# A change to a kernel

A Trainium2 kernel in raw Bass. Each change is traced through the code before it is run; then its result is given, and at the end why.

## The kernel

This version passes the check below. Parts that the changes do not touch are left out, as marked.

~~~python
from contextlib import ExitStack
import concourse.bass as bass
from concourse import mybir
ALU = mybir.AluOpType
ACT = mybir.ActivationFunctionType
F32 = mybir.dt.float32
BF16 = mybir.dt.bfloat16
I32 = mybir.dt.int32
U32 = mybir.dt.uint32
X = mybir.AxisListType.X
P = 128
MASKED_L0 = -1.0e22
MASKED_L1 = -1.0e30
EPS = 1e-5
LN_EXP_SET = "natural_log_exp_and_others"
EXP_SET = "exp_and_others"
NO_TOKEN = 1 << 20
def flamingo_gated_blocks(nc, a, out):
    B, S, D = a["x"].shape
    HEADS = 16
    HD = D // HEADS
    E0, F0, _ = a["L0_ffn_TW1"].shape
    FC = F0 // P
    RO = P // E0
    E1, _, F1X2 = a["L1_ffn_gate_up_proj"].shape
    F1 = F1X2 // 2
    C1 = F1 // P
    assert S == P and D == P and B == 8 and HD * HEADS == D
    SCALE = float(D) ** -0.5
    HG = 4
    HB = HD + 1
    VAL_STEP = P + HB
    UB = HEADS // HG
    UNITS = UB * B
    TILES = B * S // P + E1 - 1
    MAX_INNER = (TILES - 2) // 4
    MIN_INNER = 2
    LOADED = 4 * MAX_INNER + 5
    ROW = D + 1
    RECORD = ROW + D
    ctx = ExitStack()
    with ctx:
        def sb(name, shape, dt=F32):
            return ctx.enter_context(nc.sbuf_tensor(name, shape, dt))
        def ps(name, n=1):
            return ctx.enter_context(nc.psum_tensor(name, [P, 512 * n], F32))
        score_banks = [ps(f"bank{i}") for i in range(3)]
        pair_T = ps("pair_T", 2)
        bank = score_banks + [pair_T[:, 0:512], pair_T[:, 512:1024]] + [ps(f"bank{i}") for i in range(5, 8)]
        sorted_rows = nc.dram_tensor("sorted_rows", (LOADED * P, RECORD), F32, kind="Internal").ap()
        x = sb("x", [P, B, D])
        c = sb("c", [P, B, D])
        early = sb("early", [P, 35, P])
        mask_i = early[:, 0:8, :].bitcast(I32)
        pad_i = early[:, 8:16, :].bitcast(I32)
        w_raw = early[:, 16:35, :]
        mW2T = early[:, 0:32, :].rearrange("p (b c) (q r) -> p b c q r", b=B, r=RO)
        w_t = sb("w_t", [P, 19, P])
        WO, GW1, WK, WV, W1, W2, WQ, WG, WU, WD = 0, 1, 2, 3, 4, 8, 12, 13, 15, 17
        w_small = sb("w_small", [P, 2, P])
        gate2T = sb("gate2T", [P, E0])
        routerT = sb("routerT", [P, E1])
        b_out = sb("b_out", [P, D])
# ... lines 64 to 69 left out
        b_1 = sb("b_1", [P, FC])
        b_g2 = sb("b_g2", [E0, 1])
        tb1 = sb("tb1", [E0, F0])
        tb2 = sb("tb2", [E0 + 1, D])
        tw1 = sb("tw1", [P, F0 // RO, D])
        tw2 = sb("tw2", [P, D // RO, F0])
        gate_up = sb("gate_up", [P, E1, 2 * F1])
        down = sb("down", [P, E1, C1, D])
        ident = sb("ident", [P, P])
        ident_b = sb("ident_b", [P, P], BF16)
        before = sb("before", [P, P], BF16)
        ones_b = sb("ones_b", [P, P], BF16)
        head_of = sb("head_of", [P, HEADS])
        quad_of = sb("quad_of", [P, HG])
        same_row = sb("same_row", [P, RO])
        spread = sb("spread", [E0, P])
        eps = sb("eps", [P, 1])
        minus_half = sb("minus_half", [P, 1])
        empty_row = sb("empty_row", [P, RECORD])
        expert_no = sb("expert_no", [P, E1])
        expert_low = sb("expert_low", [P, E1])
# ... lines 91 to 117 left out
        h_sum = sb("h_sum", [P, B])
        gT = sb("gT", [E0, B])
        g_rows = sb("g_rows", [E0 + 1, B, P])
        g_col = sb("g_col", [P, B])
        g_mix = sb("g_mix", [P, B, RO])
        mb1 = sb("mb1", [P, FC, B])
        uT = tw1[:, :, :].rearrange("p (b c) t -> p b c t", b=B)
        q1T = [sb(f"q1T{i}", [P, P]) for i in range(2)]
        p1 = c
# ... lines 127 to 139 left out
        end_tile = sb("end_tile", [P, E1])
        tmp_te = sb("tmp_te", [P, LOADED, E1])
        tile_expert_f = sb("tile_expert_f", [P, LOADED])
        tile_expert = sb("tile_expert", [P, LOADED], I32)
        inner_i = sb("inner_i", [P, 1], I32)
        slot_i = sb("slot_i", [P, B], I32)
        x_rows = sb("x_rows", [P, B, RECORD])
        sharedT = tw1[:, 0:C1 * B, :].rearrange("p (c b) t -> p c b t", b=B)
        silu_sh = [tw1[:, 16 + 4 * i:20 + 4 * i, :].rearrange("p c t -> p (c t)") for i in range(4)]
        tail = tw2[:, :, :].rearrange("p q (c t) -> p (q c) t", t=P)
        xs_T = [tail[:, i, :] for i in range(2)]
        silu_g = [tail[:, 2 + 2 * i:4 + 2 * i, :].rearrange("p c t -> p (c t)") for i in range(2)]
        act_T = [tail[:, 6 + 2 * i:8 + 2 * i, :] for i in range(2)]
        y_out = [tail[:, 10 + i, :] for i in range(4)]
        w_tile = [tail[:, 14 + 4 * i:18 + 4 * i, :] for i in range(2)]
        sorted_in = early[:, :, :].rearrange("p c t -> p (c t)")[:, 0:LOADED * ROW].rearrange("p (t r) -> p t r", r=ROW)
        LOADS = [(0, 2), (2, 5), (5, LOADED)]
        acc_in = keys2
        ACC_LOADS = [(0, 2), (2, 6), (6, LOADED)]
        OUT_BANKS = (7, 2, 3, 6)
        SHARED = [(0, 0, 0, 1), (1, 0, 2, 3), (0, 1, 4, 5), (1, 1, 0, 1)]
        xs_in = [sb(f"xs_in{i}", [P, D]) for i in range(2)]
        token_of = [sb(f"token_of{i}", [P, 1], I32) for i in range(4)]
        names = """gates_loaded x_loaded0 x_loaded1 x_loaded2 c_loaded0 c_loaded1 c_loaded2 mask_loaded0 mask_loaded1 mask_turned0 mask_turned1 w_loaded small_loaded tw1_loaded tw2_loaded experts_loaded
            vector_step scalar_step pool_step
            ident_made consts_bf16 consts_made eps_made empty_made heads_made spread_made tanh_made
            bq_scaled wout_scaled x_plus_bout vh_scaled pad_copied pad_made mask_made
            var_ready rstd_ready rstd1_ready xn_written rows_T rows_T_out_v rows_T_out_s
            pre_ready pre_out_v pre_out_s keys_made vals_made
            scores max_made probs_made probs_T probs_T_out heads_out heads_T_out heads_back o_normed o_T o_T_out
            projected x1_made xn2_made xn2_T xn2_T_out gate_hidden gate_summed
            gate_out g_made g_spread g_mixed mb1_made g_rows_made mixed mixed_out hidden gelu_made ffn_out x2_made
            var3_ready rstd3_ready xn3_made xn3_T xn3_T_out q_ready q_out scores1 max1_made probs1 rden1_made probs1_T probs1_T_out
            attn1 x3_made var4_ready rstd4_ready xn4_made xn4_T xn4_T_out
            logits logit_max_made exp_made score_made one_hot_made ranks slots_made tiles_made rows_scaled rows_filled rows_sorted
            acc_loaded0 acc_loaded1 acc_loaded2
            shared_hidden shared_silu shared_act shared_out acc_made
            tiles_loaded0 tiles_loaded1 tiles_loaded2 tile_copied w_copied tile_T tile_T_out tile_gate tile_up tile_silu tile_act
            tile_y y_ready last_scattered fours_scattered scatter_begun y_scattered0 y_scattered1 y_scattered2 y_scattered3""".split()
        sem = {n: ctx.enter_context(nc.semaphore(n)) for n in names}
        y_scattered = [sem[f"y_scattered{i}"] for i in range(4)]
        block = ctx.enter_context(nc.Block())
        def as_row(v):
            return v.rearrange("(a d) -> a d", a=1)
        def as_col(v):
            return v.rearrange("(d a) -> d a", a=1)
        def vals_data(i):
            return vals[i][:, :].rearrange("p (g x) -> p g x", x=VAL_STEP)[:, :, 0:P].rearrange("p g (h e) -> p g h e", e=32)
        def vals_window(i, g, h):
            at = (g // 2) * 2 * VAL_STEP + (g % 2) * P + 32 * h
            return vals[i][:, at:at + 32]
        def heads_in(i):
            return bank[i][:, 0:2 * P].rearrange("p (k h e) -> p k h e", k=2, e=32)[:, :, :, 0:2 * HB].rearrange(
                "p k h (j e) -> p k j h e", e=HB)
        def in_bank(i, n=4):
            return bank[i][:, 0:n * P].rearrange("p (b t) -> p b t", t=P)
        PAIRS = UNITS // 2
        END = PAIRS + 5
        GROUPS = [(-1, "cT", 0, 3, "s"), (-1, "cT", 1, 4, "s"), (-1, "xn", 0, 1, "v"),
# ... lines 199 to 202 left out
                  (PAIRS + 3, "w", 4, 2, "s"), (PAIRS + 3, "w", 5, 0, "s")]
        PARTS = [(0, 1), (1, 4), (4, 8)]
        W_GROUPS = [(0, 2), (2, 4), (4, 8), (8, 12), (12, 16), (16, 19)]
        def group(what, j):
            return [g[1:3] for g in GROUPS].index((what, j))
        def pre_emptied(what, j):
            n = group(what, j)
            e = GROUPS[n][4]
            return sem["pre_out_" + e], sum(g[4] == e for g in GROUPS[:n + 1])
        def groups_at(s, engine=None):
            return [(n, *g[1:]) for n, g in enumerate(GROUPS) if g[0] == s and engine in (None, g[4])]
        def chain_row(p, offset):
            b, r = divmod(p - offset, 2)
            return b if r == 0 and 0 <= b < B else None
        HEADS_AT, BACK_AT, OUT_AT, GATE_AT = 3, 4, 5, 6
        def score_bank(u):
            return 6 if u == 3 else u % 3 if u < 3 else (u - 1) % 3
        STEPS = END
        @block.sync
        def _(sp):
            def load(dst, src, s, **kw):
                sp.dma_start(dst, src, **kw).then_inc(sem[s], 16)
            def load_x(i):
                rows = slice(*PARTS[i])
                load(x[:, rows, :], a["x"][rows].rearrange("b s d -> s b d"), f"x_loaded{i}")
            def load_mask(h):
                rows = slice(4 * h, 4 * h + 4)
                load(mask_i[:, rows, :], a["mask_Bx1xSxS2_ik1"][rows].rearrange("b o s k -> s (b o) k"),
                     f"mask_loaded{h}")
            load_x(0)
            load_mask(0)
            load_x(1)
            load_x(2)
            load_mask(1)
            for slot, name in ((WO, "L0_xattn_w_out"), (GW1, "L0_ffn_gate_w1"), (WK, "L1_xattn_Wk_w"),
                               (WV, "L1_xattn_Wv_w"), (WQ, "L1_xattn_Wq_w")):
                load(w_raw[:, slot, :], a[name], "w_loaded")
            for slot, name, n in ((W1, "L0_ffn_W1", FC), (WG, "L1_ffn_w_gate", C1), (WU, "L1_ffn_w_up", C1)):
                load(w_raw[:, slot:slot + n, :], a[name].rearrange("(c f) h -> f c h", c=n), "w_loaded")
            load(w_raw[:, W2:W2 + FC, :], a["L0_ffn_W2"].rearrange("h (c f) -> h c f", c=FC), "w_loaded")
            load(w_raw[:, WD:WD + C1, :], a["L1_ffn_w_down"].rearrange("h (c f) -> h c f", c=C1), "w_loaded")
            load(w_small[0:E0, 0, :], a["L0_ffn_gate_w2"], "w_loaded")
            load(w_small[0:E1, 1, :], a["L1_ffn_w_router"], "w_loaded")
            load(b_out[:], as_row(a["L0_xattn_b_out"]).partition_broadcast(P), "small_loaded")
            load(b_v[:], as_row(a["L1_xattn_Wv_b"]).partition_broadcast(P), "small_loaded")
            for dst, name in ((b_g1, "L0_ffn_gate_b1"), (b_q, "L1_xattn_Wq_b"), (b_k, "L1_xattn_Wk_b"),
                              (b_g2, "L0_ffn_gate_b2")):
                load(dst[:], as_col(a[name]), "small_loaded")
            load(b_1[:], a["L0_ffn_b1"].rearrange("(c f) -> f c", c=FC), "small_loaded", allow_slow_non_contiguous=True)
            load(tb1[:], a["L0_ffn_Tb1"], "small_loaded")
            load(tb2[0:E0, :], a["L0_ffn_Tb2"], "small_loaded")
            load(tb2[E0:E0 + 1, :], as_row(a["L0_ffn_b2"]), "small_loaded")
            load(pad_i, a["mask_BxS2_if1"].rearrange("(o b) k -> o b k", o=1).partition_broadcast(P), "small_loaded")
            sp.wait_ge(sem["mask_made"], 2)
            load(mask_next[32:P, 4:8, :], mask_b[0:P - 32, 4:8, :], "mask_turned1")
            load(mask_next[0:32, 4:8, :], mask_b[P - 32:P, 4:8, :], "mask_turned1")
            for e in range(E0):
                load(tw1[RO * e:RO * e + RO, :, :], a["L0_ffn_TW1"][e].rearrange("(q r) h -> r q h", r=RO), "tw1_loaded")
            for e in range(E0):
                load(tw2[RO * e:RO * e + RO, :, :], a["L0_ffn_TW2"][e].rearrange("(q r) f -> r q f", r=RO), "tw2_loaded")
            load(gate_up[:], a["L1_ffn_gate_up_proj"].rearrange("e h f -> h e f"), "experts_loaded")
            load(down[:], a["L1_ffn_down_proj"].rearrange("e (c f) h -> f e c h", c=C1), "experts_loaded")
            sp.wait_ge(sem["empty_made"], 3)
            load(sorted_rows.rearrange("(t p) r -> p t r", p=P),
                 empty_row[:, :].unsqueeze(1).to_broadcast([P, LOADED, RECORD]), "rows_filled")
            sp.wait_ge(sem["rows_sorted"], 16 * B)
            for i in range(len(LOADS)):
                lo, hi = LOADS[i]
                load(sorted_in[:, lo:hi, :], sorted_rows[lo * P:hi * P, 0:ROW].rearrange("(t p) r -> p t r", p=P),
                     f"tiles_loaded{i}")
                lo, hi = ACC_LOADS[i]
                load(acc_in[:, lo:hi, :], sorted_rows[lo * P:hi * P, ROW:RECORD].rearrange("(t p) d -> p t d", p=P),
                     f"acc_loaded{i}")
            sp.wait_ge(sem["tiles_made"], 1)
            inner = sp.value_load(inner_i[0:1, 0:1], min_val=MIN_INNER, max_val=MAX_INNER)
            for slot in y_scattered:
                sp.wait_ge(slot, 16 * inner + 16)
            sp.sem_inc(sem["fours_scattered"], 1)
            sp.wait_ge(sem["last_scattered"], 16)
        @block.gpsimd
        def _(pool):
            steps = [0]
            def step(i):
                steps[0] += 1
                i.then_inc(sem["pool_step"], 1)
                pool.wait_ge(sem["pool_step"], steps[0])
# ... lines 289 to 301 left out
            def make_vals(b):
                if b >= 2:
                    pool.wait_ge(sem["heads_out"], UB * (b - 1))
                pool.tensor_copy(vals_data(b % 2)[:, :, :, 0:HD], c[:, b, :].rearrange("p (g h d) -> p g h d", h=HG, d=HD)
                                 ).then_inc(sem["vals_made"], 1)
            def make_keys(b):
                pool.wait_ge(*pre_emptied("cT", 1 + b // 4))
                if b >= 2:
                    pool.wait_ge(sem["scores"], UB * (b - 1))
                pool.tensor_tensor(keys[b % 2], cT[:, b:b + 1, :].to_broadcast([P, HG, P]),
                                   quad_of[:, :].unsqueeze(2).to_broadcast([P, HG, P]), ALU.mult
                                   ).then_inc(sem["keys_made"], 1)
            def make_rstd(b):
                pool.wait_ge(sem["var_ready"], b + 4)
                step(pool.tensor_tensor(var_ln[:, b:b + 1], mv[:, 1, b, 1:2], eps[:], ALU.add))
                pool.tensor_tensor(rstd[:, 1, b:b + 1], var_ln[:, b:b + 1], minus_half[:], ALU.pow
                                   ).then_inc(sem["rstd1_ready"], 1)
            def first_rstd(i):
                lo, hi = PARTS[i]
                pool.wait_ge(sem["var_ready"], i + 1)
                step(pool.tensor_tensor(var_ln[:, lo:hi], mv[:, 0, lo:hi, 1], eps[:, :].to_broadcast([P, hi - lo]), ALU.add))
                pool.tensor_tensor(rstd[:, 0, lo:hi], var_ln[:, lo:hi], minus_half[:, :].to_broadcast([P, hi - lo]), ALU.pow
                                   ).then_inc(sem["rstd_ready"], 1)
            first_rstd(0)
            pool.wait_ge(sem["c_loaded0"], 16)
            make_vals(0)
            first_rstd(1)
            pool.wait_ge(sem["heads_made"], 1)
            make_keys(1)
            pool.wait_ge(sem["c_loaded1"], 16)
            make_vals(1)
            pool.wait_ge(sem["mask_loaded1"], 16)
            pool.wait_ge(sem["mask_made"], 1)
            pool.tensor_scalar(mask_b[:, 4:8, :], mask_i[:, 4:8, :], 0.0, MASKED_L0, ALU.is_equal, ALU.mult
# ... lines 336 to 338 left out
            pool.wait_ge(sem["tanh_made"], 1)
            pool.wait_ge(sem["small_loaded"], 11 * 16)
            step(pool.tensor_scalar(b_out[:], b_out[:], tgate[:, 0:1], None, ALU.mult))
            pool.tensor_scalar(b_q[:], b_q[:], SCALE, None, ALU.mult).then_inc(sem["bq_scaled"], 1)
            pool.wait_ge(sem["xn_written"], B)
            pool.tensor_tensor(x[:], x[:], b_out[:, :].unsqueeze(1).to_broadcast([P, B, D]), ALU.add
                               ).then_inc(sem["x_plus_bout"], 1)
            make_vals(2)
# ... lines 347 to 361 left out
            pool.iota(expert_low[:], [[1, E1]], base=-E1, channel_multiplier=0,
                      allow_small_or_imprecise_dtypes=True).then_inc(sem["consts_made"], 1)
            pool.iota(tile_no[:], [[1, LOADED]], base=0, channel_multiplier=0,
                      allow_small_or_imprecise_dtypes=True).then_inc(sem["consts_made"], 1)
            pool.tensor_scalar(pad_f[:], pad_i, 0.0, MASKED_L1, ALU.is_equal, ALU.mult).then_inc(sem["pad_copied"], 1)
# ... lines 367 to 370 left out
            make_rstd(1)
            pool.wait_ge(sem["c_loaded2"], 16)
            make_vals(4)
            pool.memset(empty_row[:, 0:D], 0.0).then_inc(sem["empty_made"], 1)
            pool.memset(empty_row[:, ROW:RECORD], 0.0).then_inc(sem["empty_made"], 1)
            pool.iota(empty_row[:, D:ROW].bitcast(I32), [[0, 1]], base=NO_TOKEN, channel_multiplier=0
                      ).then_inc(sem["empty_made"], 1)
            pool.iota(x_rows[:, :, D:ROW].bitcast(I32), [[P, B], [0, 1]], base=0, channel_multiplier=1
                      ).then_inc(sem["consts_made"], 1)
            for b in range(5, B):
                make_keys(b)
                make_rstd(b - 3)
                make_vals(b)
            for b in range(B - 3, B):
                make_rstd(b)
            pool.wait_ge(*pre_emptied("v", 1))
            pool.tensor_scalar(vh[:], vh[:], tgate[:, 1:2], None, ALU.mult).then_inc(sem["vh_scaled"], 1)
            pool.wait_ge(sem["g_made"], 1)
            pool.wait_ge(sem["consts_made"], 3)
            pool.tensor_copy(g_rows[0:E0, :, :], gT[:, :].unsqueeze(2).to_broadcast([E0, B, P])
                             ).then_inc(sem["g_rows_made"], 1)
            pool.wait_ge(sem["slots_made"], 1)
            pool.wait_ge(sem["rows_filled"], 16)
            for b in range(B):
                pool.wait_ge(sem["rows_scaled"], b + 1)
                pool.wait_ge(sem["acc_made"], b + 1)
                pool.indirect_dma_start(
                    out=sorted_rows, in_=x_rows[:, b, :], in_offset=None,
                    out_offset=bass.IndirectOffsetOnAxis(ap=slot_i[:, b:b + 1].bitcast(U32), axis=0)
                ).then_inc(sem["rows_sorted"], 16)
            pool.wait_ge(sem["tiles_made"], 1)
            inner = pool.value_load(inner_i[0:1, 0:1], min_val=MIN_INNER, max_val=MAX_INNER)
            def scatter_rows(k, t, done=None):
                pool.wait_ge(sem["y_ready"], 2 * t + 2)
                pool.sem_inc(sem["scatter_begun"], 1)
                pool.indirect_dma_start(
                    out=out.rearrange("b s d -> (b s) d"), in_=y_out[k], in_offset=None, bounds_check=B * S - 1,
                    oob_is_err=False,
                    out_offset=bass.IndirectOffsetOnAxis(ap=token_of[k][:, 0:1].bitcast(U32), axis=0)
                ).then_inc(done or y_scattered[k], 16)
            for k in range(4):
# ... lines 412 to 417 left out
        def _(act):
            A = nc.scalar.activation
            steps = [0]
            def step(i):
                steps[0] += 1
                i.then_inc(sem["scalar_step"], 1)
                act.wait_ge(sem["scalar_step"], steps[0])
            def inv_std(n, rows, done):
                step(A(var_ln[:, rows], mv[:, n, rows, 1], ACT.Ln, bias=eps[:, 0:1]))
                A(rstd[:, n, rows], var_ln[:, rows], ACT.Exp, scale=-0.5).then_inc(sem[done], 1)
            for i, (lo, hi) in enumerate(PARTS):
                act.dma_start(c[:, lo:hi, :], a["ctx_1024"][lo:hi].rearrange("b s d -> s b d")).then_inc(sem[f"c_loaded{i}"], 16)
            act.dma_start(gates[:, 0:2], as_row(a["g_xattn"]).partition_broadcast(P)).then_inc(sem["gates_loaded"], 16)
            act.dma_start(gates[:, 2:4], as_row(a["g_ffn"]).partition_broadcast(P)).then_inc(sem["gates_loaded"], 16)
            nc.scalar.preload_act_table_set(EXP_SET)
            def empty_groups(s):
                for n, what, j, at, e in groups_at(s, "s"):
                    act.wait_ge(sem["pre_ready"], n + 1)
                    if what == "k":
                        act.wait_ge(sem["small_loaded"], 11 * 16)
                        i = A(kT[:, 4 * j:4 * j + 4, :], in_bank(at), ACT.Identity, bias=b_k[:, 0:1])
                    elif what == "cT":
                        lo, hi = PARTS[j]
                        if j == 0:
                            act.wait_ge(sem["keys_made"], 1)
# ... lines 443 to 449 left out
            act.wait_ge(sem["mask_made"], 1)
            act.dma_start(mask_next[32:P, 0:4, :], mask_b[0:P - 32, 0:4, :]).then_inc(sem["mask_turned0"], 16)
            act.dma_start(mask_next[0:32, 0:4, :], mask_b[P - 32:P, 0:4, :]).then_inc(sem["mask_turned0"], 16)
            def exps(u):
                act.wait_ge(sem["max_made"], u + 1)
                if u >= 4:
                    act.wait_ge(sem["probs_T"], u - 3)
                for h in range(HG):
                    i = A(probs[u % 4][:, h, :], bank[score_bank(u)][:, h * P:(h + 1) * P], ACT.Exp, bias=neg_max[:, u, h:h + 1])
                i.then_inc(sem["probs_made"], 1)
            for p in range(STEPS):
# ... lines 461 to 484 left out
                if p == 0:
                    act.wait_ge(sem["gates_loaded"], 32)
                    A(tgate[:], gates[:], ACT.Tanh).then_inc(sem["tanh_made"], 1)
                empty_groups(p)
            act.wait_ge(sem["gate_out"], 1)
            A(gT[:], bank[2][0:E0, 0:B], ACT.Identity, scale=1.0 / S, bias=b_g2[:, 0:1]).then_inc(sem["g_made"], 1)
            nc.scalar.preload_act_table_set("gelu_apprx_tanh_and_others")
            act.wait_ge(sem["mb1_made"], 1)
# ... lines 493 to 499 left out
            for s in range(B + 6):
# ... lines 501 to 529 left out
                if 6 <= s:
                    b = s - 6
                    act.wait_ge(sem["xn4_T"], b + 1)
                    A(xnT[:, b, :], bank[7][:, 0:P], ACT.Copy).then_inc(sem["xn4_T_out"], 1)
            act.wait_ge(sem["logit_max_made"], 1)
            A(score[:], logit_max[:], ACT.Exp, scale=-1.0).then_inc(sem["exp_made"], 1)
            def shared_silu(i):
                act.wait_ge(sem["shared_hidden"], 2 * i + 1)
                A(silu_sh[i], bank[SHARED[i][2]][:], ACT.Silu).then_inc(sem["shared_silu"], 1)
            def scale_rows(lo, hi):
                for b in range(lo, hi):
                    A(x_rows[:, b, 0:D], xn[:, b, :], ACT.Copy, scale=score[:, b:b + 1]).then_inc(sem["rows_scaled"], 1)
            shared_silu(0)
            shared_silu(1)
            act.wait_ge(sem["score_made"], 1)
            scale_rows(0, 4)
            shared_silu(2)
            scale_rows(4, B)
            shared_silu(3)
            act.wait_ge(sem["tiles_made"], 1)
            inner = act.value_load(inner_i[0:1, 0:1], min_val=MIN_INNER, max_val=MAX_INNER)
            def tile_T_out(k, t):
                act.wait_ge(sem["tile_T"], t + 1)
                A(xs_T[k % 2], bank[k % 2][:, 0:P], ACT.Copy).then_inc(sem["tile_T_out"], 1)
            def w_copy(k, t, e):
                if t is not None:
                    act.wait_ge(sem["tile_up"], t - 1)
                A(w_tile[k % 2].rearrange("p c f -> p (c f)"),
                  gate_up[:, bass.ds(e, 1), :].rearrange("p a f -> p (a f)"), ACT.Copy).then_inc(sem["w_copied"], 1)
            def tile_silu(k, t):
                act.wait_ge(sem["tile_gate"], t + 1)
                A(silu_g[k % 2], bank[2 + k % 2][:, 0:F1], ACT.Silu).then_inc(sem["tile_silu"], 1)
            def experts_of(t, n):
                _, e = nc.values_load_multi_w_load_instructions(
                    tile_expert[0:1, bass.ds(t, n)], engines=(mybir.EngineType.Activation,), min_val=0, max_val=E1 - 1,
                    skip_runtime_bounds_check_because="a count, and clamped to the last expert where it is computed")
                return e
            def four(i, n=4):
                e = experts_of(4 * i + 3, n)
                for k in range(n):
                    t = 4 * i + k
                    w_copy(k + 3, t + 3, e[k])
                    tile_T_out(k + 3, t + 3)
                    tile_silu(k + 2, t + 2)
            act.wait_ge(sem["experts_loaded"], 32)
            e = experts_of(0, 3)
            w_copy(0, None, e[0])
            w_copy(1, None, e[1])
            tile_T_out(0, 0)
            tile_T_out(1, 1)
            tile_silu(0, 0)
            w_copy(2, 2, e[2])
            tile_T_out(2, 2)
            tile_silu(1, 1)
            four(0)
            with act.Fori(1, inner) as i:
                four(i)
            four(inner, 2)
            tile_silu(0, 4 * inner + 4)
        @block.vector
        def _(v):
            steps = [0]
            def step(i):
                steps[0] += 1
                i.then_inc(sem["vector_step"], 1)
                v.wait_ge(sem["vector_step"], steps[0])
            def row_stats(n, b):
                step(v.bn_stats(stats[:, b, :], x[:, b, :]))
                return v.bn_aggr(mv[:, n, b, :], stats[:, b, :])
            def normed(n, b, done):
                v.tensor_scalar(xn[:, b, :], x[:, b, :], mv[:, n, b, 0:1], rstd[:, n, b:b + 1],
                                ALU.subtract, ALU.mult).then_inc(sem[done], 1)
            v.wait_ge(sem["ident_made"], 1)
            step(v.tensor_reduce(head_of[:], ident[:, :].rearrange("p (h d) -> p h d", d=HD), X, ALU.add))
            v.tensor_reduce(quad_of[:], head_of[:, :].rearrange("p (g h) -> p h g", h=HG), X, ALU.add
                            ).then_inc(sem["heads_made"], 1)
            v.tensor_reduce(same_row[:], ident[:, :].rearrange("p (e r) -> p r e", r=RO), X, ALU.add
                            ).then_inc(sem["vector_step"], 1)
            step(v.tensor_copy(spread[:, :].rearrange("p (e r) -> p e r", r=RO),
                               ident[0:E0, 0:E0].unsqueeze(2).to_broadcast([E0, E0, RO])))
            steps[0] += 1
            v.wait_ge(sem["vector_step"], steps[0])
            def first_stats(j):
                v.wait_ge(sem[f"x_loaded{j}"], 16)
                for b in range(*PARTS[j]):
                    i = v.bn_stats(stats[:, b, :], x[:, b, :])
                step(i)
                for b in range(*PARTS[j]):
                    i = v.bn_aggr(mv[:, 0, b, :], stats[:, b, :])
                i.then_inc(sem["var_ready"], 1)
            def make_mask():
                v.wait_ge(sem["mask_loaded0"], 16)
                v.tensor_scalar(mask_b[:, 0:4, :], mask_i[:, 0:4, :], 0.0, MASKED_L0, ALU.is_equal, ALU.mult
                                ).then_inc(sem["mask_made"], 1)
            def first_normed(j):
                v.wait_ge(sem["rstd_ready"], j + 1)
                for b in range(*PARTS[j]):
                    normed(0, b, "xn_written")
            def empty_groups(s):
                for n, what, j, at, e in groups_at(s, "v"):
# ... lines 630 to 634 left out
                    elif what == "k":
                        v.wait_ge(sem["small_loaded"], 11 * 16)
                        i = v.tensor_scalar(kT[:, rows, :], in_bank(at), b_k[:, 0:1], None, ALU.add)
                    elif what == "v":
                        v.wait_ge(sem["small_loaded"], 11 * 16)
                        i = v.tensor_tensor(vh[:, rows, :], in_bank(at), b_v[:, :].unsqueeze(1).to_broadcast([P, 4, D]),
                                            ALU.add)
# ... lines 642 to 651 left out
            v.tensor_tensor(keys[0], bank[3][:, 0:P].unsqueeze(1).to_broadcast([P, HG, P]),
                            quad_of[:, :].unsqueeze(2).to_broadcast([P, HG, P]), ALU.mult).then_inc(sem["keys_made"], 1)
            first_normed(0)
            make_mask()
# ... lines 656 to 704 left out
            v.tensor_tensor(g_mix[:], g_col[:, :].unsqueeze(2).to_broadcast([P, B, RO]),
                            same_row[:, :].unsqueeze(1).to_broadcast([P, B, RO]), ALU.mult).then_inc(sem["g_mixed"], 1)
            v.wait_ge(sem["g_spread"], 2)
            v.tensor_tensor(mb1[:], bank[7][:, 0:FC * B].rearrange("p (c b) -> p c b", b=B),
                            b_1[:, :].unsqueeze(2).to_broadcast([P, FC, B]), ALU.add).then_inc(sem["mb1_made"], 1)
            w1_rows = w_t[:, W1:W1 + FC, :].rearrange("p c (q r) -> p (c q) r", r=RO)
            for m in range(16):
# ... lines 712 to 722 left out
            for s in range(B + 6):
# ... lines 724 to 753 left out
                if 4 <= s < B + 4:
                    b = s - 4
                    v.wait_ge(sem["x3_made"], b + 1)
                    row_stats(3, b).then_inc(sem["var4_ready"], 1)
            v.wait_ge(sem["logits"], 1)
            v.wait_ge(sem["consts_made"], 8)
            logits = bank[7][:, P:P + B * E1].rearrange("p (b e) -> p b e", e=E1)
            experts = expert_no[:, :].unsqueeze(1).to_broadcast([P, B, E1])
            v.tensor_reduce(logit_max[:], logits, X, ALU.max).then_inc(sem["logit_max_made"], 1)
            v.wait_ge(sem["logit_max_made"], 1)
            step(v.tensor_tensor(tmp_be[:], logits, logit_max[:, :].unsqueeze(2).to_broadcast([P, B, E1]), ALU.is_equal))
            step(v.scalar_tensor_tensor(out=tmp_be[:], in0=tmp_be[:], scalar=-float(E1), in1=experts, op0=ALU.mult, op1=ALU.add))
            step(v.tensor_reduce(choice[:], tmp_be[:], X, ALU.min))
            choices = choice[:, :].unsqueeze(2).to_broadcast([P, B, E1])
            numbers = expert_low[:, :].unsqueeze(1).to_broadcast([P, B, E1])
            v.tensor_tensor(one_hot_b[:], numbers, choices, ALU.is_equal).then_inc(sem["one_hot_made"], 1)
            v.tensor_tensor(one_hot[:], numbers, choices, ALU.is_equal).then_inc(sem["vector_step"], 1)
            steps[0] += 1
            v.wait_ge(sem["exp_made"], 1)
            step(v.tensor_scalar(score[:], score[:], 1.0, None, ALU.add))
            v.reciprocal(score[:], score[:]).then_inc(sem["score_made"], 1)
            def shared_act(i):
                f, h, gate_bank, up_bank = SHARED[i]
                v.wait_ge(sem["shared_hidden"], 2 * i + 2)
                v.wait_ge(sem["shared_silu"], i + 1)
                v.tensor_tensor(sharedT[:, f, 4 * h:4 * h + 4, :].rearrange("p b t -> p (b t)"),
                                bank[up_bank][:], silu_sh[i], ALU.mult).then_inc(sem["shared_act"], 1)
            def add_shared(b):
                v.wait_ge(sem["shared_out"], b + 1)
                v.scalar_tensor_tensor(out=x_rows[:, b, ROW:RECORD], in0=bank[OUT_BANKS[b % 4]][:, 0:P],
                                       scalar=tgate[:, 3:4], in1=x[:, b, :], op0=ALU.mult, op1=ALU.add
                                       ).then_inc(sem["acc_made"], 1)
            shared_act(0)
            v.wait_ge(sem["ranks"], 1)
            step(v.tensor_scalar(tiles_i[:], bank[6][:, 256:256 + E1], float(P - 1), None, ALU.add))
            step(v.tensor_scalar(tiles_i[:], tiles_i[:], 7, None, ALU.logical_shift_right))
# ... lines 790 to 796 left out
            with nc.allow_low_precision("whole numbers"):
                v.tensor_reduce(slot_i[:], tmp_be[:], X, ALU.add).then_inc(sem["slots_made"], 1)
            for b in range(4):
                add_shared(b)
# ... lines 801 to 809 left out
            step(v.tensor_scalar(inner_i[:], end_tile[:, E1 - 1:E1], -2.0, float(4 * MIN_INNER), ALU.add, ALU.max))
            v.tensor_scalar(inner_i[:], inner_i[:], 2, None, ALU.logical_shift_right).then_inc(sem["tiles_made"], 1)
            v.wait_ge(sem["tiles_made"], 1)
            inner = v.value_load(inner_i[0:1, 0:1], min_val=MIN_INNER, max_val=MAX_INNER)
            def tile_copy(k, t, first=False):
                if not first:
                    v.wait_ge(sem["tile_T"], t - 1)
                v.tensor_copy(xs_in[k % 2][:], sorted_in[:, bass.ds(t, 1), 0:D].rearrange("p a d -> p (a d)")
                              ).then_inc(sem["tile_copied"], 1)
            def tile_act(k, t):
                v.wait_ge(sem["tile_silu"], t + 1)
                v.wait_ge(sem["tile_up"], t + 1)
                v.tensor_tensor(act_T[k % 2].rearrange("p c t -> p (c t)"), bank[4 + k % 2][:, 0:F1], silu_g[k % 2],
                                ALU.mult).then_inc(sem["tile_act"], 1)
            def y_scaled(k, t, scattered):
                if scattered is not None:
                    v.wait_ge(y_scattered[k], scattered)
                v.tensor_copy(token_of[k][:], sorted_in[:, bass.ds(t, 1), D:ROW].rearrange("p a d -> p (a d)").bitcast(I32)).then_inc(sem["y_ready"], 1)
                v.wait_ge(sem["tile_y"], t + 1)
                v.scalar_tensor_tensor(out=y_out[k], in0=bank[6 + k % 2][:, 0:P], scalar=tgate[:, 3:4],
                                       in1=acc_in[:, bass.ds(t, 1), :].rearrange("p a d -> p (a d)"),
                                       op0=ALU.mult, op1=ALU.add).then_inc(sem["y_ready"], 1)
# ... lines 832 to 858 left out
        def _(pe):
            mm = pe.matmul
            def transpose(to, rows):
                n = rows.shape[0]
                return pe.transpose(to, rows, ident[0:n, 0:n])
            def col(i, n=1):
                return slice(i * P, (i + n) * P)
            BUSY = {("cT", 0): 6, ("cT", 1): 1, ("xn", 0): 3}
            def keep_busy(n):
                for _ in range(n):
                    mm(bank[2][:, 0:P], ident[:], ident[:], start=True, stop=True)
            def run_groups(s):
                for n, what, j, at, e in groups_at(s):
# ... lines 872 to 889 left out
                    elif what == "w":
                        pe.wait_ge(sem["w_loaded"], 12 * 16)
                        lo, hi = W_GROUPS[j]
                        for m in range(hi - lo):
# ... lines 894 to 909 left out
            def scores(p):
                b = p // 2
                if p == B:
                    pe.wait_ge(*pre_emptied("xn", 2))
                    pe.wait_ge(sem["mask_turned1"], 32)
                if p == 2:
                    pe.wait_ge(*pre_emptied("xn", 1))
                    pe.wait_ge(sem["mask_turned0"], 32)
                for u in (2 * p, 2 * p + 1):
                    if u >= 4:
# ... lines 920 to 934 left out
            def probs_transposed(q):
                if q == 0:
                    pe.wait_ge(*pre_emptied("cT", 1))
                else:
                    pe.wait_ge(sem["probs_T_out"], q)
                for u in (2 * q, 2 * q + 1):
                    pe.wait_ge(sem["probs_made"], u + 1)
                    for h in range(HG):
                        n = transpose(bank[3 + u % 2][:, col(h)], probs[u % 4][:, h, :])
                    n.then_inc(sem["probs_T"], 1)
# ... lines 945 to 991 left out
                    mm(bank[7][:, col(1)], oT[:], w_t[:, WO, :], start=True, stop=True).then_inc(sem["projected"], 1)
                b = chain_row(p, GATE_AT)
                if b is not None:
                    pe.wait_ge(sem["xn2_T_out"], b + 1)
                    mm(bank[7][:, col(1)], w_t[:, GW1, :], xnT[:, b, :], start=True, stop=True).then_inc(sem["gate_hidden"], 1)
                if 2 <= p < PAIRS + 2:
                    values(p - 2)
                run_groups(p)
            pe.wait_ge(*pre_emptied("w", 3))
            pe.wait_ge(sem["gate_summed"], B)
            mm(bank[2][0:E0, 0:B], gate2T[:], h_sum[:], start=True, stop=True).then_inc(sem["gate_out"], 1)
            pe.wait_ge(sem["g_made"], 1)
            mm(bank[2][:, 16:16 + B], spread[:], gT[:], start=True, stop=True).then_inc(sem["g_spread"], 1)
            for f in range(FC):
                n = mm(bank[7][:, f * B:(f + 1) * B], tb1[:, col(f)], gT[:], start=True, stop=True)
            n.then_inc(sem["g_spread"], 1)
            pe.wait_ge(*pre_emptied("w", 3))
            pe.wait_ge(sem["g_mixed"], 1)
            pe.wait_ge(sem["tw1_loaded"], 16 * E0)
            pe.wait_ge(sem["tw2_loaded"], 16 * E0)
            def mix(m):
                if m >= 4:
                    pe.wait_ge(sem["mixed_out"], m - 3)
                for j in range(4):
                    f, h = divmod(m - 8, 2)
                    w = tw1[:, 4 * m + j, :] if m < 8 else tw2[:, 4 * h + j, col(f)]
                    n = mm(bank[3 + m % 4][:, col(j)], w, g_mix[:], start=True, stop=True)
                n.then_inc(sem["mixed"], 1)
            for m in range(10):
                mix(m)
            pe.wait_ge(*pre_emptied("w", 5))
            pe.wait_ge(sem["mixed_out"], 8)
            for b in range(B):
                if b >= 2:
                    pe.wait_ge(sem["gelu_made"], b - 1)
                for f in range(FC):
                    n = mm(bank[b % 2][:, col(f)], mW1T[:, b, :, :].rearrange("p q r -> p (q r)")[:, col(f)],
                           xnT[:, b, :], start=True, stop=True)
# ... lines 1030 to 1036 left out
            def shared_part(w, h, at):
                mm(bank[at][:], w_t[:, w, :], xnT[:, 4 * h:4 * h + 4, :], start=True, stop=True
                   ).then_inc(sem["shared_hidden"], 1)
            for s in range(B + 8):
# ... lines 1041 to 1048 left out
                if 8 <= s:
# ... lines 1050 to 1052 left out
                    if b == B - 1:
                        n.then_inc(sem["logits"], 1)
                if 4 <= s < B + 4:
                    b = s - 4
# ... lines 1057 to 1092 left out
            def shared(i):
                f, h, gate_bank, up_bank = SHARED[i]
                for w, at in ((WG, gate_bank), (WU, up_bank)):
                    shared_part(w + f, h, at)
            pe.wait_ge(sem["q_out"], B)
            shared_part(WG + 1, 0, 2)
            pe.wait_ge(sem["one_hot_made"], 1)
            pe.wait_ge(sem["consts_bf16"], 3)
            mm(bank[6][:, P:P + B * E1], before[:], one_hot_b[:], start=True, stop=False, skip_group_check=True)
            for b in range(B - 1):
                mm(bank[6][:, P + (b + 1) * E1:P + B * E1], ones_b[:],
                   one_hot_b[:, b:b + 1, :].to_broadcast([P, B - 1 - b, E1]), start=False, stop=(b == B - 2),
                   skip_group_check=True)
            for b in range(B):
                n = mm(bank[6][:, 256:256 + E1], ones_b[:], one_hot_b[:, b, :], start=False, stop=(b == B - 1),
                       skip_group_check=True)
            n.then_inc(sem["ranks"], 1)
            def shared_down(h):
                for b in range(4 * h, 4 * h + 4):
                    if b == 3:
                        pe.wait_ge(sem["slots_made"], 1)
                    if b >= 4:
                        pe.wait_ge(sem["acc_made"], b - 3)
                    for f in range(C1):
                        n = mm(bank[OUT_BANKS[b % 4]][:, 0:P], sharedT[:, f, b, :], w_t[:, WD + f, :],
                               start=(f == 0), stop=(f == C1 - 1))
                    n.then_inc(sem["shared_out"], 1)
            shared_part(WU + 1, 0, 3)
            shared(2)
            pe.wait_ge(sem["shared_act"], 2)
            shared_down(0)
            shared(3)
            pe.wait_ge(sem["shared_act"], 4)
            shared_down(1)
            for _ in range(9):
                mm(bank[0][:], ident[:], w_t[:, WG:WG + 4, :], start=True, stop=True)
            pe.wait_ge(sem["experts_loaded"], 32)
            pe.wait_ge(sem["acc_made"], B)
            pe.wait_ge(sem["tiles_made"], 1)
            inner = pe.value_load(inner_i[0:1, 0:1], min_val=MIN_INNER, max_val=MAX_INNER)
            def experts_of(t, n):
                _, e = nc.values_load_multi_w_load_instructions(
                    tile_expert[0:1, bass.ds(t, n)], engines=(mybir.EngineType.PE,), min_val=0, max_val=E1 - 1,
                    skip_runtime_bounds_check_because="a count, and clamped to the last expert where it is computed")
                return e
            def tile_transpose(k, t):
                pe.wait_ge(sem["tile_copied"], t + 1)
                transpose(bank[k % 2][:, 0:P], xs_in[k % 2][:]).then_inc(sem["tile_T"], 1)
            def tile_hidden(k, t):
                pe.wait_ge(sem["tile_T_out"], t + 1)
                pe.wait_ge(sem["w_copied"], t + 1)
                for at, half, done in ((2, 0, "tile_gate"), (4, C1, "tile_up")):
                    for f in range(C1):
                        n = mm(bank[at + k % 2][:, col(f)], w_tile[k % 2][:, half + f, :], xs_T[k % 2], start=True, stop=True)
                    n.then_inc(sem[done], 1)
            def tile_down(k, t, e, first=False):
                pe.wait_ge(sem["tile_act"], t + 1)
                if not first:
                    pe.wait_ge(sem["y_ready"], 2 * t)
                for f in range(C1):
                    n = mm(bank[6 + k % 2][:, 0:P], act_T[k % 2][:, f, :],
                           down[:, bass.ds(e, 1), f, :].rearrange("p a h -> p (a h)"), start=(f == 0), stop=(f == C1 - 1))
                n.then_inc(sem["tile_y"], 1)
            tile_transpose(0, 0)
# ... lines 1157 to 1160 left out
            def four(i, first=False, last=False):
                e = experts_of(4 * i, 5 if last else 4)
                for k in range(4):
                    t = 4 * i + k
                    tile_down(k, t, e[k], first and k == 0)
                    if not last or k < 2:
                        tile_transpose(k + 3, t + 3)
                    if not last or k < 3:
                        tile_hidden(k + 2, t + 2)
                if last:
                    tile_down(0, t + 1, e[4])
# ... lines 1172 to 1175 left out
_INS = ['x', 'ctx_1024', 'mask_Bx1xSxS2_ik1', 'mask_BxS2_if1', 'g_xattn', 'g_ffn', 'L0_xattn_w_out', 'L0_xattn_b_out',
        'L0_ffn_gate_w1', 'L0_ffn_gate_b1', 'L0_ffn_gate_w2', 'L0_ffn_gate_b2', 'L0_ffn_W1', 'L0_ffn_b1', 'L0_ffn_W2',
        'L0_ffn_b2', 'L0_ffn_TW1', 'L0_ffn_Tb1', 'L0_ffn_TW2', 'L0_ffn_Tb2', 'L1_xattn_Wq_w', 'L1_xattn_Wq_b',
        'L1_xattn_Wk_w', 'L1_xattn_Wk_b', 'L1_xattn_Wv_w', 'L1_xattn_Wv_b', 'L1_ffn_w_router', 'L1_ffn_gate_up_proj',
        'L1_ffn_down_proj', 'L1_ffn_w_gate', 'L1_ffn_w_up', 'L1_ffn_w_down']
def kernel(**inputs):
# ... lines 1182 to 1187 left out
    for name in _INS:
        arr = _np.ascontiguousarray(inputs[name])
        arrays[f"in_{name}"] = arr
        args[name] = nc.dram_tensor(f"in_{name}", arr.shape, _mybir.dt.from_np(arr.dtype), kind="ExternalInput").ap()
    out = nc.dram_tensor("out_x", inputs["x"].shape, _mybir.dt.float32, kind="ExternalOutput").ap()
# ... lines 1193 to 1196 left out
~~~

## The check

Each version is built for the chip and then run in the instruction-level simulator with its race detector on. The run must end, and the outputs must be finite and agree with the reference within bounds. A version can fail by a data race, a semaphore race, a deadlock, NaN or inf, wrong values, a read of memory that it has not written, or a refusal by the build. The simulator fills memory that was never written with NaN and refuses most reads of bytes that still belong to an earlier tile. The race detector takes semaphore waits and drains, with what follows from them, as order. Queue order serves between TensorE's matmuls and transposes, except in the row-tile case below; on another engine it does not order a compute instruction's write after an earlier compute instruction's read, whatever the distance. It also counts as data races, when nothing orders them, two engines on one PSUM bank and 32-partition quadrant, reads included; two matmuls from different row tiles of one tiling mode into one bank and quadrant; and two Pool instructions in which different Q7 cores both read or both write the same 16 partitions, the cores being counted from each operand's start partition. A wait on an engine's compute instruction covers its earlier compute instructions. Most reads of SBUF or PSUM bytes last written under another tensor's name are refused, padding included.

## Change 1, to the kernel above

~~~diff
--- before.py
+++ after.py
@@ -36,6 +36,7 @@
     MAX_INNER = (TILES - 2) // 4
     MIN_INNER = 2
     LOADED = 4 * MAX_INNER + 5
+    FILLS = (LOADED + 3) // 4
     ROW = D + 1
     RECORD = ROW + D
     ctx = ExitStack()
@@ -256,15 +257,28 @@
             sp.wait_ge(sem["mask_made"], 2)
             load(mask_next[32:P, 4:8, :], mask_b[0:P - 32, 4:8, :], "mask_turned1")
             load(mask_next[0:32, 4:8, :], mask_b[P - 32:P, 4:8, :], "mask_turned1")
+            def in_flight(s, begun, most=3):
+                if begun >= most:
+                    sp.wait_ge(sem[s], 16 * (begun - most + 1))
             for e in range(E0):
+                in_flight("tw1_loaded", e)
                 load(tw1[RO * e:RO * e + RO, :, :], a["L0_ffn_TW1"][e].rearrange("(q r) h -> r q h", r=RO), "tw1_loaded")
             for e in range(E0):
+                in_flight("tw2_loaded", e)
                 load(tw2[RO * e:RO * e + RO, :, :], a["L0_ffn_TW2"][e].rearrange("(q r) f -> r q f", r=RO), "tw2_loaded")
-            load(gate_up[:], a["L1_ffn_gate_up_proj"].rearrange("e h f -> h e f"), "experts_loaded")
-            load(down[:], a["L1_ffn_down_proj"].rearrange("e (c f) h -> f e c h", c=C1), "experts_loaded")
+            for e in range(E1):
+                in_flight("experts_loaded", e)
+                load(gate_up[:, e, :], a["L1_ffn_gate_up_proj"][e], "experts_loaded")
+            for e in range(0, E1, 2):
+                in_flight("experts_loaded", E1 + e // 2)
+                load(down[:, e:e + 2, :, :], a["L1_ffn_down_proj"][e:e + 2].rearrange("e (c f) h -> f e c h", c=C1),
+                     "experts_loaded")
             sp.wait_ge(sem["empty_made"], 3)
-            load(sorted_rows.rearrange("(t p) r -> p t r", p=P),
-                 empty_row[:, :].unsqueeze(1).to_broadcast([P, LOADED, RECORD]), "rows_filled")
+            for n in range(FILLS):
+                in_flight("rows_filled", n)
+                lo, hi = 4 * n, min(4 * n + 4, LOADED)
+                load(sorted_rows[lo * P:hi * P, :].rearrange("(t p) r -> p t r", p=P),
+                     empty_row[:, :].unsqueeze(1).to_broadcast([P, hi - lo, RECORD]), "rows_filled")
             sp.wait_ge(sem["rows_sorted"], 16 * B)
             for i in range(len(LOADS)):
                 lo, hi = LOADS[i]
@@ -390,7 +404,7 @@
             pool.tensor_copy(g_rows[0:E0, :, :], gT[:, :].unsqueeze(2).to_broadcast([E0, B, P])
                              ).then_inc(sem["g_rows_made"], 1)
             pool.wait_ge(sem["slots_made"], 1)
-            pool.wait_ge(sem["rows_filled"], 16)
+            pool.wait_ge(sem["rows_filled"], 16 * FILLS)
             for b in range(B):
                 pool.wait_ge(sem["rows_scaled"], b + 1)
                 pool.wait_ge(sem["acc_made"], b + 1)
@@ -571,7 +585,7 @@
                     w_copy(k + 3, t + 3, e[k])
                     tile_T_out(k + 3, t + 3)
                     tile_silu(k + 2, t + 2)
-            act.wait_ge(sem["experts_loaded"], 32)
+            act.wait_ge(sem["experts_loaded"], 16 * (E1 + E1 // 2))
             e = experts_of(0, 3)
             w_copy(0, None, e[0])
             w_copy(1, None, e[1])
@@ -1126,7 +1140,7 @@
             shared_down(1)
             for _ in range(9):
                 mm(bank[0][:], ident[:], w_t[:, WG:WG + 4, :], start=True, stop=True)
-            pe.wait_ge(sem["experts_loaded"], 32)
+            pe.wait_ge(sem["experts_loaded"], 16 * (E1 + E1 // 2))
             pe.wait_ge(sem["acc_made"], B)
             pe.wait_ge(sem["tiles_made"], 1)
             inner = pe.value_load(inner_i[0:1, 0:1], min_val=MIN_INNER, max_val=MAX_INNER)
~~~

### Trace

1. Hunks in order.
 - A constant `FILLS = (LOADED + 3) // 4` is added.
 - On sync, a helper `in_flight(s, begun, most=3)` waits for `16 * (begun - most + 1)` on `s`. It is placed before each `tw1`, `tw2`, `gate_up`, `down` and `sorted_rows` fill load.
 - `gate_up` is loaded per expert, `down` per two experts, and the fill four tiles at a time.
 - The Pool wait on `rows_filled` becomes `16 * FILLS`.
 - The Activation wait on `experts_loaded` becomes `16 * (E1 + E1 // 2)`.
 - The TensorE wait on `experts_loaded` changes in the same way.

2. Sizes. Do the slices cover the old ranges? `E1` is not printed. The fill goes `lo, hi = 4 * n, min(4 * n + 4, LOADED)`. Because `LOADED = 4 * MAX_INNER + 5`, it is one more than a multiple of four, and `FILLS` is `MAX_INNER + 2`. With `E1` = 16 as a trial, `TILES` = 23, `MAX_INNER` = 5, `LOADED` = 25 and `FILLS` = 7. The trips are 0..4, 4..8, a middle one 12..16, and the last 24..25. Every row tile is written once, and the broadcast `[P, hi - lo, RECORD]` has the shape of its destination, `[P, 1, RECORD]` on the last trip. Coverage is complete.

3. Expert loads. `gate_up[:, e, :]` is `[P, 2 * F1]`, and the source `a[...][e]` is `[D, F1X2]` with D = 128, so the shapes agree. `down[:, e:e + 2, :, :]` is `[P, 2, C1, D]`, against the source order f, e, c, h. For even `E1` there are `E1 // 2` such loads, so the total of `E1 + E1 // 2` increments of 16 is exact: 24 loads and 384 at `E1` = 16. An odd `E1` would add one more load than the count and a slice past the end. The printed lines do not fix the parity, though `P + B * E1` must not reach past column 256 of bank 6, which puts `E1` at 16 or below. No fault follows from this.

4. Can the final waits pass early? Pool waits `16 * FILLS`, and sync issues exactly `FILLS` fills of 16, so the full sum means that all have landed. Activation and TensorE wait for the full sum on `experts_loaded`. `tw1_loaded` and `tw2_loaded` are still waited at `16 * E0`, the whole of what is issued. Each of these waits needs every increment, so the consumers of `tw1`, `tw2`, `gate_up`, `down` and `sorted_rows` stay ordered. A data race through them is ruled out.

5. Can the new sync waits hang? `in_flight("tw1_loaded", 3)` waits for 16 with three loads already issued, which supply 48. For a middle trip, `e = 5` waits for 48 with 80 to come. The last fill, n = 6, waits for 64 with 96 to come. For `down`, `begun = E1 + e // 2` continues the count: at e = 0 it is 16, so the wait is `16 * 14` = 224 with 256 issued. None waits on another engine, and every awaited amount is already in flight. Sync's later work (fill, tile loads) is only delayed, and `empty_made` comes from Pool without using these loads in the printed lines. This finds no cycle.

6. Which increments meet the new waits? At `e = 3` the wait is `tw1_loaded >= 16`, and loads 0, 1 and 2 are all outstanding on that one semaphore. Nothing on sync waits between them: the helper returns without waiting for `begun` 0, 1 and 2. Is load 0 forced to be the one that brings 16? The Trainium skill page on DMA bandwidth and descriptors says that completion is not FIFO per issuing engine. It also says that two DMAs in flight sharing a semaphore let a threshold be met by the later one's increments before the earlier one has landed. Load 1 or load 2 can therefore bring the value to 16, as can a mixture of partial counts. This is a wait that different increments can meet.

7. Does a later trip settle it? At `e = 4` the wait is 32 with loads 0 to 3 issued. Any two of the four, or a mix, can meet it. The wait at `e = 3` did not establish which load finished, so the ambiguity carries on. The same holds for `tw2_loaded` at the third trip on, for `experts_loaded` from `e = 3` (16 with 48 outstanding), and for `rows_filled` from n = 3. It needs `E0` of at least four for the first site. `spread` splits P as `(e r)` with `RO = P // E0`, but `E0` itself is not printed. Independently, `rows_filled` reaches it because `FILLS = MAX_INNER + 2`: with the minimum `MIN_INNER` = 2 as a bound on `MAX_INNER`, `FILLS` is at least 4, so n = 3 is reached.

8. Is the ambiguity harmless because nothing is read on the strength of it? In data terms it is: the waits only throttle, and step 4 shows that each reader waits for the full sum. The listed failure, however, concerns the wait itself and not a later read. The existing code keeps clear of it: `x_loaded0..2`, `mask_loaded0/1`, `tiles_loaded0..2` and `y_scattered0..3` are separate semaphores wherever a part is waited for, and shared ones such as `w_loaded` (12 loads, `12 * 16`) and `small_loaded` (11 loads) are waited only at their full total. The new partial waits are the first printed ones on a DMA semaphore with several DMAs unordered. The suspicion does not close.

9. Other neighbours. The fills write disjoint DRAM rows, and the scatter into `sorted_rows` waits for all of them. `empty_row` is read only after `empty_made` reaches 3. The loads into `tw1` and `tw2` come at the same place as before in sync's program, only later in time, and the aliases `uT`, `sharedT` and `tail` are used after the TensorE waits on the full counts. No new SBUF is taken, and the operands are plain HWDGE copies.

10. Weighing. Coverage, totals, deadlock and data order come out sound. The one fault found is the set of partial waits from `in_flight`, where three or more unordered DMAs feed one semaphore and any of them can satisfy the threshold. It arises on every schedule at the first throttled trip. The remaining doubt is whether the detector treats loads of one queue as ordered, or lets a wait pass that only throttles. The forecast is a semaphore race, first at `tw1_loaded` if `E0` exceeds three, otherwise at a later site.

Verdict before the run: it fails with a semaphore race (chance of passing: 19 in 100).

### Result

The version failed with a semaphore race.

~~~text
SemaphoreRace: SP (I-87) waits for semaphore $113 tw1_loaded >= 16, which can be met by SP (I-83) (incremented it to 16) and also by SP (I-85) (incremented it to 48): on hardware the wait may pass after either.
~~~

## Trying a fix

Step 6 found it: I-87 is the helper's `tw1_loaded >= 16` wait at `e = 3`; I-83 reaching 16 and I-85 reaching 48 fit loads 0 and 2. A repair must count every load issued; `in_flight` alone cures all four sequences, limit of three kept.

~~~diff
--- before.py
+++ after.py
@@ -259,6 +259,6 @@
             load(mask_next[0:32, 4:8, :], mask_b[P - 32:P, 4:8, :], "mask_turned1")
             def in_flight(s, begun, most=3):
-                if begun >= most:
-                    sp.wait_ge(sem[s], 16 * (begun - most + 1))
+                if begun and begun % most == 0:
+                    sp.wait_ge(sem[s], 16 * begun)
             for e in range(E0):
                 in_flight("tw1_loaded", e)
~~~

Each sync wait now needs all increments issued so far on its semaphore, and later ones are ordered after it, so no subset can meet it. At most three loads per sequence stay outstanding, and the consumers' totals are unchanged. `down` continues the count from `E1`. Every awaited amount is already issued, so no deadlock is added. The remaining risk is a left-out partial wait on one of these semaphores, or a fault the first race hid. Chance of passing: 90 in 100.

The patched version passed the check.

The run confirms that no reported race remains and that no second fault was hidden; the patched version was not run on a chip. Waiting for every load issued so far cures the ambiguity. It gives up the rolling overlap: at every third load sync lets all three finish, where the change meant to issue one more as soon as one landed. All four semaphores go through the same helper, so no other place needs mending. The try's "A repair must count every load issued" is too strict: it holds here for sync's wait on one shared semaphore, but one semaphore per in-flight slot would be another repair.

## Why change 1 failed

The rule is that every increment a wait does not count, and that could also bring the value to the threshold, must be ordered after the wait or after the increments that the wait counts. At `tw1_loaded >= 16`, with three loads issued, the increments of loads 1 and 2 are ordered after neither. The Trainium skill's page on DMA bandwidth and descriptors gives the reason: completion is not FIFO per issuing engine.

On a chip the reported wait appears harmless (not run): it only paces sync's issue, and the printed readers wait for full sums, such as `16 * E0`. The kernel before the change had no partial wait on these semaphores: its loads were issued unpaced and waited at their totals.

The trace in hindsight. The forecast was right, and step 6 decided it. Step 7 is false in "at the third trip on": `in_flight` first waits when `begun` is 3, the fourth trip. The result settles step 10's doubts: the increments of these loads on one queue are not taken as ordered for this wait, and the wait, which only paces, is still reported. It also settles that `E0` is at least four. Step 2's `E1` of 16 was a trial value, and step 7's lower bound on `FILLS` rested on `MAX_INNER` being no smaller than `MIN_INNER`. The patched version shows that pacing on one shared semaphore passes when each wait takes in all that has been issued.

To carry over. When a change paces DMA loads by waiting for part of a shared semaphore's total, check whether another unfinished load could also bring the value to that threshold. Waiting for everything issued so far removes the doubt but drains the loads in flight; one semaphore per in-flight slot, with the earlier load waited before reuse, makes each wait mean one load.
